# A change to a kernel

A Trainium2 kernel in raw Bass. Each change is traced through the code before it is run; then its result is given, and at the end why.

## The inputs

The reference program's inputs, by name, type and shape:

~~~text
x: float32 [8, 64, 64, 192]
L0_conv_w_q: float32 [192, 24]
L0_conv_w_k: float32 [192, 24]
L0_conv_w_v: float32 [192, 24]
L0_conv_w_o: float32 [24, 192]
L0_conv_gamma: float32 []
L1_conv_norm_w: float32 [192]
L1_conv_norm_b: float32 [192]
L1_conv_sel_w1: float32 [16, 4]
L1_conv_sel_b1: float32 [16]
L1_conv_sel_w2: float32 [4, 16]
L1_conv_sel_b2: float32 [4]
L1_conv_fc1_w: float32 [384, 192]
L1_conv_fc1_b: float32 [384]
L1_conv_conv_w: float32 [384, 1, 3]
L1_conv_conv_b: float32 [384]
L1_conv_fc2_w: float32 [192, 384]
L1_conv_fc2_b: float32 [192]
~~~

## The kernel

This version passes the check below. Parts that the changes do not touch are left out, as marked.

~~~python
import concourse.bass as bass
from concourse import mybir
from contextlib import ExitStack
F32 = mybir.dt.float32
F32R = mybir.dt.float32r
I32 = mybir.dt.int32
ALU = mybir.AluOpType
ACT = mybir.ActivationFunctionType
AX = mybir.AxisListType
P = 128
B, HH, WW, C = 8, 64, 64, 192
L = HH * WW
HC = C // 2
D = C // 8
DIN = 2 * C
M1 = DIN // P
CH = 512
NCH = L // CH
TC = CH // P
NT = L // P
G = 32
WARM = 4
RW = CH // WW
NQ = NT // WARM
PS_SLOTS = 8
LN_EPS = 1e-5
OW = C + 1
QT = 4
AHEAD = 5 * QT
PAIRS = NT * QT
N_STEPS = 15
N_SETUP = 7 + M1 + 2 + 2 + 1
N_DIR = 17
def conv_seq_two_layers(nc, x, wqkv, wo, gamma, nwb, nwc, nbc, nb0, sw1, sb1, sw2, sb2,
                        fc1, fc1b, cw, cb, fc2, fc2b, consts, out):
    ctx = ExitStack()
    with ctx:
        def sb(name, shape, dt=F32):
            return ctx.enter_context(nc.sbuf_tensor(name, shape, dt))
        def sem(name):
            return ctx.enter_context(nc.semaphore(name))
# ... lines 42 to 45 left out
        WQKV = sb("WQKV", [HC, 2, 3 * G])
        WO = sb("WO", [P, OW])
        gam = sb("gam", [P, 1])
        NWB = sb("NWB", [P, C])
        NWC = sb("NWC", [HC, 2])
        NBC = sb("NBC", [HC, 2])
# ... lines 52 to 54 left out
        CW = sb("CW", [P, M1, 3])
        CB = sb("CB", [P, M1])
# ... lines 57 to 62 left out
        RANK = sb("RANK", [1, 4])
        nbm = sb("nbm", [P, 1])
        XL = sb("XL", [P, 2, TC, C])
        XTC = sb("XTC", [HC, 2, 2, CH])
        QA = sb("QA", [P, L], F32R)
        KA = sb("KA", [P, L], F32R)
        VT = sb("VT", [G, 2, CH])
        V = sb("V", [P, NT, G])
        QC = sb("QC", [P, 5 * P], F32R)
        MP = sb("MP", [P, 5, QT])
        NM = sb("NM", [P, TC])
        PE_ = sb("PE_", [P, PS_SLOTS, CH])
        PVS = sb("PVS", [P, CH])
        XR = sb("XR", [P, TC, C])
        RS = sb("RS", [P, 2])
        X1 = sb("X1", [P, NT, C])
        ST = sb("ST", [P, TC, 6])
        CST = sb("CST", [P, 5, TC])
        TMP = sb("TMP", [P, 6, TC])
        nmr = sb("nmr", [P, TC])
        rstd = sb("rstd", [P, TC])
        XN = sb("XN", [P, TC, C])
        GW = sb("GW", [P, TC, C])
        GS = sb("GS", [P, NT])
        GG = sb("GG", [P, NT])
        DV = sb("DV", [P, NT])
        SA = sb("SA", [P, 2])
        XNT = sb("XNT", [HC, 2, L])
        HB = sb("HB", [P, 2, M1, CH + 2])
        T = sb("T", [P, 2, M1, CH])
        SC = sb("SC", [1, 4])
        HID = sb("HID", [1, 16])
        LG = sb("LG", [1, 4, 16])
        LO = sb("LO", [1, 4])
        MX = sb("MX", [1, 1])
        EQ = sb("EQ", [1, 4])
        DF = sb("DF", [1, 1])
        DI = sb("DI", [1, 1], I32)
        PS = ctx.enter_context(nc.psum_tensor("PS", [P, 8, CH], F32))
# ... lines 102 to 111 left out
        high_done = sem("high_done")
        low_done = sem("low_done")
        vt_done = sem("vt_done")
        v_ready = sem("v_ready")
        vzero = sem("vzero")
        parts_copied = [sem(f"parts_copied{i}") for i in range(NCH // 2)]
        q5_loaded = sem("q5_loaded")
        qt_loaded = [sem(f"qt_loaded{k}") for k in range(4)]
        s1_done = sem("s1_done")
        max_done = sem("max_done")
        nm_ready = sem("nm_ready")
        m4_moved = sem("m4_moved")
        mrow_done = sem("mrow_done")
        qm_ready = sem("qm_ready")
        s2_done = sem("s2_done")
        exp_done = sem("exp_done")
        pv_done = sem("pv_done")
        pvs_ready = sem("pvs_ready")
        xr_loaded = sem("xr_loaded")
        o_done = sem("o_done")
        rs_ready = sem("rs_ready")
        x1_ready = sem("x1_ready")
        bn_done = sem("bn_done")
        pool_step = sem("pool_step")
# ... lines 136 to 141 left out
        xnt_a = sem("xnt_a")
# ... lines 143 to 165 left out
            (CB[:, :], cb), (W2[:, :, :], fc2), (B2[:, :], fc2b), (SW1[:, :, :], sw1), (SB1[:, :], sb1),
            (SW2[:, :, :], sw2), (SB2[:, :], sb2), (RANK[:, :], consts[3, 0:1, 0:4]),
        ]
        NW = len(loads)
        def score_bank(j, t):
            return (4, 5, 0, 1)[t % 4] if isinstance(j, int) and j == NCH - 1 else 4 + t % 2
        def carry(engine):
            engine.sem_inc(carried, 1)
        @block.sync
        def _(sp):
            for dst, src in loads:
                sp.dma_start(dst, src).then_inc(wload, 16)
            def chunk_of(tensor, b, c):
                return tensor[bass.ds(b, 1), :, bass.ds(c * TC, TC), :].rearrange("a p i c -> (a p) i c")
            def load_x(n, c):
                sp.wait_ge(xt_done, n * NCH + (c + 1))
                carry(sp)
                sp.dma_start(XL[:, c % 2], chunk_of(x_t, n, c)).then_inc(xl_loaded[c % 2], 16)
            def copy_parts(n, i):
                sp.wait_ge(low_done, n * NCH + (2 * i + 4))
                carry(sp)
                cols = slice(i * 2 * CH, (i + 1) * 2 * CH)
                for dst, g, s in ((QA, 1, 0), (QA, 3, 2), (KA, 2, 0), (KA, 3, 1)):
                    sp.dma_start(dst[g * G:(g + 1) * G, cols].bitcast(F32),
                                 dst[s * G:(s + 1) * G, cols].bitcast(F32)).then_inc(parts_copied[i], 16)
            def first_tiles(n):
                sp.wait_ge(parts_copied[0], n * 64 + 64)
                sp.dma_start(QC[:, :].bitcast(F32), QA[:, 0:5 * P].bitcast(F32)).then_inc(q5_loaded, 16)
            def prepare(n):
                for c in range(2, NCH):
                    load_x(n, c)
                    if c % 2 == 0 and c >= 4:
                        copy_parts(n, c // 2 - 2)
                    if c == 5:
                        first_tiles(n)
                for i in (NCH // 2 - 2, NCH // 2 - 1):
                    copy_parts(n, i)
            def load_query(tile, k, tiles=1):
                sp.dma_start(QC[:, k * P:(k + tiles) * P].bitcast(F32),
                             QA[:, bass.ds(tile * P, tiles * P)].bitcast(F32)).then_inc(qt_loaded[k], 16)
            def first_window(b):
                sp.wait_ge(s1_done, b * PAIRS + AHEAD)
                for t in range(5, 9):
                    load_query(t, t % 4)
            def residual(b, j):
                sp.wait_ge(x1_ready, b * (2 * NCH) + j * 2 + 2)
                sp.dma_start(XR[:, :, :], chunk_of(x_t, b, j)).then_inc(xr_loaded, 16)
            def attend(b, j, tiles):
                for k in range(tiles):
                    sp.wait_ge(s1_done, b * PAIRS + j * (4 * QT) + (AHEAD + (k + 1) * QT))
                    load_query(j * 4 + (9 + k), (k + 1) % 4)
                    if k == 1:
                        residual(b, j)
                if tiles < 2:
                    residual(b, j)
            def attention(b):
                with sp.Fori(0, NCH - 3) as j:
                    attend(b, j, 4)
                attend(b, NCH - 3, 3)
                attend(b, NCH - 2, 0)
                attend(b, NCH - 1, 0)
            def store(b, c):
                sp.wait_ge(out_ready, b * NCH + c + 2)
                sp.dma_start(chunk_of(out_t, b, c), X1[:, bass.ds(c * TC, TC), :]).then_inc(stored, 16)
            load_x(0, 0)
            load_x(0, 1)
            prepare(0)
            first_window(0)
            with sp.Fori(0, B - 1) as b:
                attention(b)
                load_x(b + 1, 0)
# ... lines 237 to 244 left out
            with sp.Fori(0, NCH) as c:
                store(B - 1, c)
            sp.wait_ge(stored, 16 * NCH * B + 16)
        @block.gpsimd
        def _(pool):
# ... lines 250 to 256 left out
            def statistics(b, c):
                n = b * (NCH * N_STEPS) + c * N_STEPS
                step = [0]
                def op(*parts):
                    for out, x, y, how in parts:
                        step[0] += 1
                        pool.tensor_tensor(out, x, y, how).then_inc(pool_step, 1)
                    pool.wait_ge(pool_step, n + step[0])
                pool.wait_ge(bn_done, b * (2 * NCH) + c * 2 + 2)
                pool.wait_ge(xn_ready, b * NT + c * TC + 1)
                msum, mdiff, vsum, a, y, w = (TMP[:, k, :] for k in range(6))
                op((mdiff, ST[:, :, 1], ST[:, :, 4], ALU.subtract), (vsum, ST[:, :, 2], ST[:, :, 5], ALU.add))
# ... lines 269 to 278 left out
            def weigh(b, c):
                pool.wait_ge(xn_ready, b * NT + c * TC + (TC + 1))
                pool.wait_ge(gs_ready, b * NCH + c + 1)
                pool.tensor_tensor(GW[:, :, :], XN[:, :, :], NWB[:, :].unsqueeze(1).broadcast_to([P, TC, C]),
                                   ALU.mult).then_inc(gw_ready, 1)
                xv = X1[:, bass.ds(c * TC, TC), :]
                pool.tensor_tensor(xv, xv, B2[:, :].unsqueeze(1).broadcast_to([P, TC, C]), ALU.add).then_inc(x1b_ready, 1)
            def attention(b):
                with pool.Fori(0, NCH - 1) as c:
                    statistics(b, c)
                    weigh(b, c)
# ... lines 290 to 297 left out
        def _(act):
# ... lines 299 to 303 left out
            def copy_xt(n, c):
                act.wait_ge(xt_done, n * NCH + (c + 3))
                act.wait_ge(proj_done, n * NCH + (c + 1))
                nc.scalar.activation(XTC[:, c % 2, 0, :], PS[0:HC, 2 * (c % 2), :], ACT.Copy).then_inc(xtc_a, 1)
            def high_parts(n, c):
                act.wait_ge(proj_done, n * NCH + (c + 3))
                cols = slice(c * CH, (c + 1) * CH)
                nc.scalar.activation(VT[:, c % 2, :], PS[2 * G:3 * G, 4 + c % 2, :], ACT.Copy)
                nc.scalar.activation(QA[0:G, cols], PS[0:G, 4 + c % 2, :], ACT.Copy)
                nc.scalar.activation(KA[G:2 * G, cols], PS[G:2 * G, 4 + c % 2, :], ACT.Copy).then_inc(high_done, 1)
            def copy_sums(b, j):
                act.wait_ge(pv_done, b * (NCH * NQ) + j * NQ + (NQ + 2))
                act.wait_ge(o_done, b * (2 * NCH) + j * 2 + 2)
                nc.scalar.activation(PVS[:, :], PS[:, 6, :], ACT.Copy).then_inc(pvs_ready, 1)
            def copy_xnt(b, c, k):
                act.wait_ge(xnt_done, b * (2 * NCH) + c * 2 + (k + 3))
                nc.scalar.activation(XNT[:, k, bass.ds(c * CH, CH)], PS[0:HC, 7, :], ACT.Copy).then_inc(xnt_a, 1)
            def normalise(b, j, t):
                if t == 0:
                    act.wait_ge(rstd_ready, b * NCH + j + 2)
                    act.wait_ge(xnt_done, b * (2 * NCH) + j * 2 + 2)
                    act.wait_ge(gw_ready, b * NCH + j + 1)
                nc.scalar.activation(XN[:, t, :], X1[:, bass.ds(j * TC + t, 1), :].rearrange("p a c -> p (a c)"),
                                     ACT.Identity, bias=nmr[:, t:t + 1], scale=rstd[:, t:t + 1]).then_inc(xn_ready, 1)
            def turn(b, n):
                if b is not None:
                    copy_sums(b, NCH - 1)
                if n is not None:
                    copy_xt(n, 0)
                for c in range(NCH):
                    if n is not None:
                        if c < NCH - 1:
                            copy_xt(n, c + 1)
                        high_parts(n, c)
                    if b is not None:
                        if c == 3:
                            for t in range(TC):
                                normalise(b, NCH - 1, t)
                        if c in (4, 5):
                            copy_xnt(b, NCH - 1, c - 4)
            def maximum_row(b, j):
                act.wait_ge(mrow_done, b * NCH + j + 1)
                nc.scalar.activation(QA[0:1, bass.ds(j * CH, CH)], PS[0:1, 7, :], ACT.Copy).then_inc(qm_ready, 1)
            def attend(b, j, with_max, with_out):
                for t in range(NT):
                    if t % WARM == 0:
                        act.wait_ge(pv_done, b * (NCH * NQ) + j * NQ + (t // WARM + 1))
                    act.wait_ge(s2_done, b * (NCH * NT) + j * NT + (t + 1))
                    nc.scalar.activation(PE_[:, t % PS_SLOTS, :], PS[:, score_bank(j, t), :], ACT.Exp).then_inc(exp_done, 1)
                    if with_out:
                        if t == 3:
                            copy_sums(b, j - 1)
                        if t in range(17, 17 + TC):
                            normalise(b, j - 1, t - 17)
                        if t in (22, 26):
                            copy_xnt(b, j - 1, 0 if t == 22 else 1)
                    if with_max and t == 30:
                        maximum_row(b, j + 1)
            def attention(b):
                maximum_row(b, 0)
                attend(b, 0, True, False)
                with act.Fori(1, NCH - 1) as j:
                    attend(b, j, True, True)
                attend(b, NCH - 1, False, True)
            def hidden_chunk(b, c, s):
                act.wait_ge(conv_done, b * NCH + c + 1)
                for m in range(M1):
                    act.wait_ge(fc1_done, b * (NCH * M1) + c * M1 + (m + 1))
                    nc.scalar.activation(HB[:, s, m, 1:CH + 1], PS[:, 3 + m, :], ACT.Identity,
                                         bias=FB1[:, m:m + 1]).then_inc(h_ready, 1)
            def middle_tap(b, c, s):
                act.wait_ge(fc2_done, b * (2 * NCH) + c * 2 + 2)
                act.wait_ge(h_ready, b * (NCH * M1) + c * M1 + 2 * M1)
                for m in range(M1):
                    ins = nc.scalar.activation(T[:, s, m, :], HB[:, s, m, 1:CH + 1], ACT.Identity,
                                               bias=CB[:, m:m + 1], scale=CW[:, m, 1:2])
                ins.then_inc(mid_ready, 1)
            def gelu(b, c, s):
                act.wait_ge(conv_done, b * NCH + c + 3)
                nc.scalar.activation(T[:, s], T[:, s], ACT.Gelu).then_inc(gelu_done, 1)
            def feed_forward(b):
                hidden_chunk(b, 0, 0)
                middle_tap(b, 0, 0)
                hidden_chunk(b, 1, 1)
                with act.Fori(0, NCH // 2 - 1) as i:
                    for u in range(2):
                        gelu(b, i * 2 + u, u)
                        middle_tap(b, i * 2 + (u + 1), 1 - u)
                        hidden_chunk(b, i * 2 + (u + 2), u)
                gelu(b, NCH - 2, 0)
                middle_tap(b, NCH - 1, 1)
                gelu(b, NCH - 1, 1)
# ... lines 396 to 404 left out
        def _(dve):
            dve.wait_ge(wload, 16 * NW)
            nc.vector.tensor_scalar(WO[:, 0:C], WO[:, 0:C], gam[:, 0:1], None, ALU.mult).then_inc(setup, 1)
            nc.vector.tensor_reduce(nbm[:, :], NB0[:, :], AX.X, ALU.add).then_inc(wprep, 1)
            dve.wait_ge(wprep, 1)
            nc.vector.tensor_scalar(nbm[:, :], nbm[:, :], 1.0 / C, None, ALU.mult).then_inc(setup, 1)
            dve.wait_ge(wb1, 1)
            for k in range(2):
                nc.vector.tensor_scalar(W1[:, k, :], W1[:, k, :], NWC[:, k:k + 1], None, ALU.mult).then_inc(setup, 1)
            dve.sem_inc(setup, 1)
            dve.wait_ge(setup, N_SETUP)
            def copy_xt(n, c):
                dve.wait_ge(xt_done, n * NCH + (c + 3))
                dve.wait_ge(proj_done, n * NCH + (c + 1))
                nc.vector.tensor_copy(XTC[:, c % 2, 1, :], PS[0:HC, 2 * (c % 2) + 1, :]).then_inc(xtc_v, 1)
            def low_parts(n, c):
                cols = slice(c * CH, (c + 1) * CH)
                dve.wait_ge(high_done, n * NCH + (c + 1))
                nc.vector.tensor_tensor(QA[2 * G:3 * G, cols], PS[0:G, 4 + c % 2, :], QA[0:G, cols].bitcast(F32),
                                        ALU.subtract)
                nc.vector.scalar_tensor_tensor(KA[0:G, cols], PS[G:2 * G, 4 + c % 2, :], ident[G:2 * G, G:G + 1],
                                               KA[G:2 * G, cols].bitcast(F32), ALU.add, ALU.subtract).then_inc(low_done, 1)
            def copy_v(n, c):
                dve.wait_ge(vt_done, n * NCH + (c + 1))
                nc.vector.tensor_copy(V[:, c * TC:(c + 1) * TC, 0:D],
                                      PS[:, 6, 0:TC * G].rearrange("p (t e) -> p t e", e=G)[:, :, 0:D]).then_inc(v_ready, 1)
            def take_max(b, unit, tile, quarter, bank):
                dve.wait_ge(s1_done, b * PAIRS + unit + 1)
                if isinstance(quarter, int):
                    where = MP[:, tile, quarter:quarter + 1]
                else:
                    where = MP[:, tile, bass.ds(quarter, 1)]
                nc.vector.tensor_reduce(where, PS[:, bank:bank + 2, :], AX.XY, ALU.max).then_inc(max_done, 1)
            def join_max(b, j, units):
                dve.wait_ge(max_done, b * PAIRS + units + 2)
                nc.vector.tensor_reduce(NM[:, :], MP[:, 0:TC, :], AX.X, ALU.max, negate=True).then_inc(nm_ready, 1)
            def add_layer0(b, j, h):
                n = b * (2 * NCH) + j * 2
                if h == 0:
                    dve.wait_ge(xr_loaded, b * (16 * NCH) + j * 16 + 16)
                    dve.wait_ge(stored, b * (16 * NCH) + 16)
                dve.wait_ge(o_done, n + (h + 3))
                ov = PS[:, 7, 0:2 * OW].rearrange("p (t c) -> p t c", c=OW)
                nc.vector.reciprocal(RS[:, :], ov[:, :, C]).then_inc(rs_ready, 1)
                dve.wait_ge(rs_ready, n + (h + 1))
                for t in range(2):
                    ins = nc.vector.scalar_tensor_tensor(
                        X1[:, bass.ds(j * TC + (2 * h + t), 1), :].rearrange("p a c -> p (a c)"),
                        ov[:, t, 0:C], RS[:, t:t + 1], XR[:, 2 * h + t, :], ALU.mult, ALU.add)
                ins.then_inc(x1_ready, 1)
            def token_statistics(b, j, h):
                if h == 0:
                    dve.wait_ge(rstd_ready, b * NCH + j + 1)
                dve.wait_ge(x1_ready, b * (2 * NCH) + j * 2 + (h + 3))
                carry(dve)
                for t in range(2):
                    ins = nc.vector.bn_stats(ST[:, 2 * h + t, :],
                                             X1[:, bass.ds(j * TC + (2 * h + t), 1), :].rearrange("p a c -> p (a c)"))
                ins.then_inc(bn_done, 1)
            def sum_weighted(b, j):
                dve.wait_ge(gw_ready, b * NCH + j + 2)
                nc.vector.tensor_reduce(GS[:, bass.ds(j * TC, TC)], GW[:, :, :], AX.X, ALU.add).then_inc(gs_ready, 1)
            def attend(b, j, units, with_out):
                for u in range(max(units, 1)):
                    if u < units:
                        take_max(b, j * (4 * QT) + (AHEAD + u), (u // QT + 1) % 4, u % QT, 2 * (u % 2))
                    if with_out:
                        if u == 2 or units == 0:
                            add_layer0(b, j - 1, 0)
                        if u == 3 or units == 0:
                            token_statistics(b, j - 1, 0)
                        if u == 4 or units == 0:
                            add_layer0(b, j - 1, 1)
                            token_statistics(b, j - 1, 1)
                        if u == min(14, units - 1) or units == 0:
                            sum_weighted(b, j - 1)
                    if u == 3 * QT - 1:
                        join_max(b, j + 1, j * (4 * QT) + (AHEAD + 3 * QT))
                        dve.wait_ge(nm_ready, b * NCH + j + 2)
            def attention(b):
                attend(b, 0, 4 * QT, False)
                with dve.Fori(1, NCH - 2) as j:
                    attend(b, j, 4 * QT, True)
                attend(b, NCH - 2, 3 * QT, True)
                attend(b, NCH - 1, 0, True)
            step = [0]
            def link(b, ins):
                step[0] += 1
                ins.then_inc(dir_step, 1)
                dve.wait_ge(dir_step, b * N_DIR + step[0])
            def gradient_input(b):
                dve.wait_ge(gs_ready, b * NCH + (NCH + 1))
                nc.vector.tensor_scalar(GG[:, :], GS[:, :], 1.0 / C, nbm[:, 0:1], ALU.mult, ALU.add).then_inc(g_ready, 1)
            def gradient_sums(b):
                step[0] = 0
                dve.wait_ge(diff_done, b + 1)
                link(b, nc.vector.tensor_copy(DV[:, :], PS[:, 7, NT:2 * NT]))
                link(b, nc.vector.tensor_tensor(DV[:, 0:NT - 1], PS[:, 7, NT + 1:2 * NT], DV[:, 0:NT - 1], ALU.subtract))
                link(b, nc.vector.tensor_reduce(SA[:, 0:1], PS[:, 7, 0:NT], AX.X, ALU.add, apply_absolute_value=True))
                link(b, nc.vector.tensor_reduce(SA[:, 1:2], DV[:, 0:NT - 1], AX.X, ALU.add, apply_absolute_value=True))
                dve.sem_inc(sa_ready, 1)
# ... lines 506 to 525 left out
            def turn(b, n):
                if n is not None:
                    copy_xt(n, 0)
                for c in range(NCH):
                    if n is not None:
                        if c < NCH - 1:
                            copy_xt(n, c + 1)
                        low_parts(n, c)
                        if c >= 1:
                            copy_v(n, c - 1)
                    if b is not None:
                        if c in (0, 1):
                            add_layer0(b, NCH - 1, c)
                            token_statistics(b, NCH - 1, c)
                        if c == 5:
                            sum_weighted(b, NCH - 1)
                            gradient_input(b)
                        if c == 6:
                            gradient_sums(b)
                        if c == 7:
                            choose_direction(b)
                if n is not None:
                    copy_v(n, NCH - 1)
            def halos(b, c, s):
                dve.wait_ge(h_ready, b * (NCH * M1) + c * M1 + 2 * M1)
                nc.vector.tensor_copy(HB[:, 1 - s, :, CH + 1:CH + 2], HB[:, s, :, 1:2])
                nc.vector.tensor_copy(HB[:, s, :, 0:1], HB[:, 1 - s, :, CH:CH + 1]).then_inc(halo, 1)
                dve.wait_ge(halo, b * (NCH + 1) + c + 1)
            def first_tap(b, c, s):
                dve.wait_ge(mid_ready, b * NCH + c + 1)
                for m in range(M1):
                    ins = nc.vector.scalar_tensor_tensor(T[:, s, m, :], HB[:, s, m, 0:CH], CW[:, m, 0:1], T[:, s, m, :],
                                                         ALU.mult, ALU.add)
                ins.then_inc(tap, 1)
            def last_tap(b, c, s):
                dve.wait_ge(tap, b * NCH + c + 1)
                for m in range(M1):
                    ins = nc.vector.scalar_tensor_tensor(T[:, s, m, :], HB[:, s, m, 2:CH + 2], CW[:, m, 2:3], T[:, s, m, :],
                                                         ALU.mult, ALU.add)
                ins.then_inc(conv_done, 1)
            def add_layer1(b, c):
                dve.wait_ge(x1b_ready, b * NCH + c + 1)
                for h in range(2):
                    dve.wait_ge(fc2_done, b * (2 * NCH) + c * 2 + (h + 5))
                    xv = X1[:, bass.ds(c * TC + 2 * h, 2), :]
                    ins = nc.vector.tensor_tensor(xv, PS[:, 6 + h, 0:2 * C].rearrange("p (t c) -> p t c", c=C), xv, ALU.add)
                ins.then_inc(out_ready, 1)
            def ahead(n, quarter, tiles):
                if n is not None:
                    for k in tiles:
                        take_max(n, quarter * 5 + k, k, quarter, 0)
            def end_ahead(n):
                if n is not None:
                    join_max(n, 0, AHEAD)
                    dve.wait_ge(nm_ready, n * NCH + 1)
                    nc.vector.tensor_copy(MP[:, 0, :], MP[:, 4, :]).then_inc(m4_moved, 1)
                    dve.wait_ge(m4_moved, n + 1)
            def feed_forward(b, n):
                nc.vector.memset(HB[:, 0, :, 0:1], 0.0).then_inc(halo, 1)
                ahead(n, 0, (0, 1, 2, 3, 4))
                halos(b, 1, 1)
                first_tap(b, 0, 0)
                last_tap(b, 0, 0)
                with dve.Fori(0, NCH // 2 - 1) as i:
                    for u in range(2):
                        ahead(n, i + 1, (0,) if u == 0 else (3,))
                        halos(b, i * 2 + (u + 2), u)
                        first_tap(b, i * 2 + (u + 1), 1 - u)
                        ahead(n, i + 1, (1,) if u == 0 else (4,))
                        last_tap(b, i * 2 + (u + 1), 1 - u)
                        ahead(n, i + 1, (2,) if u == 0 else ())
                        add_layer1(b, i * 2 + u)
                end_ahead(n)
                nc.vector.memset(HB[:, 1, :, CH + 1:CH + 2], 0.0).then_inc(halo, 1)
                dve.wait_ge(halo, b * (NCH + 1) + NCH + 1)
                first_tap(b, NCH - 1, 1)
                last_tap(b, NCH - 1, 1)
                add_layer1(b, NCH - 2)
                add_layer1(b, NCH - 1)
            turn(None, 0)
            for q in range(QT):
                ahead(0, q, range(5))
            end_ahead(0)
            with dve.Fori(0, B - 1) as b:
                attention(b)
                turn(b, b + 1)
                feed_forward(b, b + 1)
            attention(B - 1)
            turn(B - 1, None)
            feed_forward(B - 1, None)
        @block.tensor
        def _(pe):
# ... lines 618 to 648 left out
            def v_by_key(n, c):
                pe.wait_ge(high_done, n * NCH + (c + 1))
                pe.wait_ge(v_ready, n * NCH + (c + 1))
                for t in range(TC):
                    ins = nc.tensor.matmul(PS[:, 6, t * G:(t + 1) * G], VT[:, c % 2, t * P:(t + 1) * P],
                                           ident[0:G, 0:G], start=True, stop=True)
                ins.then_inc(vt_done, 1)
            def scores_for_max(b, unit, slot, quarter, bank, free):
                pe.wait_ge(max_done, b * PAIRS + unit + free)
                for h in range(2):
                    if isinstance(quarter, int):
                        keys = KA[:, (2 * quarter + h) * CH:(2 * quarter + h + 1) * CH]
                    else:
                        keys = KA[:, bass.ds(quarter * (2 * CH) + h * CH, CH)]
                    ins = nc.tensor.matmul(PS[:, bank + h, :], QC[:, slot * P:(slot + 1) * P], keys, start=True, stop=True)
                ins.then_inc(s1_done, 1)
            def maximum_row(b, j):
                pe.wait_ge(nm_ready, b * NCH + j + 1)
                for t in range(TC):
                    ins = nc.tensor.transpose(PS[0:1, 7, t * P:(t + 1) * P], NM[:, t:t + 1], ident[:, :])
                ins.then_inc(mrow_done, 1)
            def output_projection(b, j, h):
                if h == 0:
                    pe.wait_ge(pvs_ready, b * NCH + j + 2)
                pe.wait_ge(x1_ready, b * (2 * NCH) + j * 2 + (h + 2))
                for t in range(2):
                    ins = nc.tensor.matmul(PS[:, 7, t * OW:(t + 1) * OW], PVS[:, (2 * h + t) * P:(2 * h + t + 1) * P],
                                           WO[:, :], start=True, stop=True)
                ins.then_inc(o_done, 1)
            def transpose_xn(b, j, k):
                if k == 0:
                    pe.wait_ge(x1_ready, b * (2 * NCH) + j * 2 + 4)
                    pe.wait_ge(xn_ready, b * NT + j * TC + (TC + 1))
                else:
                    pe.wait_ge(xnt_a, b * (2 * NCH) + j * 2 + 1)
                for t in range(TC):
                    ins = nc.tensor.transpose(PS[0:HC, 7, t * P:(t + 1) * P], XN[:, t, k * HC:(k + 1) * HC], ident[:, :])
                ins.then_inc(xnt_done, 1)
            def sums_quad(b, j, q):
                pe.wait_ge(exp_done, b * (NCH * NT) + j * NT + (WARM * q + WARM + 2))
                if q == 0:
                    pe.wait_ge(pvs_ready, b * NCH + j + 1)
                for g in range(WARM):
                    t = WARM * q + g
                    ins = nc.tensor.matmul(PS[g * G:(g + 1) * G, 6, :], V[:, t, :], PE_[:, t % PS_SLOTS, :],
                                           start=(q == 0), stop=(q == NQ - 1))
                ins.then_inc(pv_done, 1)
            def attend(b, j, units, with_out):
                pe.wait_ge(qm_ready, b * NCH + j + 1)
                def maxima(u):
                    if u < units:
                        if u % QT == 0:
                            slot = (u // QT + 1) % 4
                            per = 7 if slot else 6
                            pe.wait_ge(qt_loaded[slot], b * (16 * per) + j * 16 + 16)
                        scores_for_max(b, j * (4 * QT) + (AHEAD + u), (u // QT + 1) % 4, u % QT, 2 * (u % 2), 1)
                for q in range(NQ):
                    for g in range(WARM):
                        t = WARM * q + g
                        if units or t < 2:
                            pe.wait_ge(exp_done, b * (NCH * NT) + j * NT + (t + 1))
                        elif t < 4:
                            pe.wait_ge(max_done, b * PAIRS + (PAIRS + 2))
                        else:
                            pe.wait_ge(exp_done, b * (NCH * NT) + j * NT + (t - 1))
                        nc.tensor.matmul(PS[:, score_bank(j, t), :], KA[:, t * P:(t + 1) * P], QA[:, bass.ds(j * CH, CH)],
                                         start=True, stop=True).then_inc(s2_done, 1)
                        if g == 1:
                            maxima(2 * q)
                            if with_out and q in (1, 2):
                                output_projection(b, j - 1, q - 1)
                            if with_out and q in (5, 6):
                                transpose_xn(b, j - 1, q - 5)
                            if q == NQ - 1 and units:
                                if with_out:
                                    pe.wait_ge(xnt_a, b * (2 * NCH) + j * 2)
                                maximum_row(b, j + 1)
                            maxima(2 * q + 1)
                    if q >= 1:
                        sums_quad(b, j, q - 1)
                    elif with_out:
                        sums_quad(b, j - 1, NQ - 1)
            def attention(b):
                pe.wait_ge(v_ready, b * NCH + (NCH + 1))
                maximum_row(b, 0)
                attend(b, 0, 4 * QT, False)
                with pe.Fori(1, NCH - 2) as j:
                    attend(b, j, 4 * QT, True)
                attend(b, NCH - 2, 3 * QT, True)
                attend(b, NCH - 1, 0, True)
                sums_quad(b, NCH - 1, NQ - 1)
            def turn(b, n):
                if n is not None:
                    transpose_x(n, 0)
                for c in range(NCH):
                    if n is not None:
                        if c < NCH - 1:
                            transpose_x(n, c + 1)
                        project(n, c)
                        if c >= 1:
                            v_by_key(n, c - 1)
                    if b is not None:
                        if c in (0, 1):
                            output_projection(b, NCH - 1, c)
                        if c in (4, 5):
                            transpose_xn(b, NCH - 1, c - 4)
                        if c == 6:
                            pe.wait_ge(g_ready, b + 1)
                            pe.wait_ge(xnt_a, b * (2 * NCH) + 2 * NCH)
                            nc.tensor.matmul(PS[:, 7, 0:NT], wdiff[:, :], GG[:, :], start=True, stop=True)
                            nc.tensor.matmul(PS[:, 7, NT:2 * NT], swap[:, :], GG[:, :],
                                             start=True, stop=True).then_inc(diff_done, 1)
                        if c == 7:
                            pe.wait_ge(sa_ready, b + 1)
                            nc.tensor.matmul(PS[:, 7, 0:2], mean_w[:, :], SA[:, :], start=True, stop=True).then_inc(mean_done, 1)
                if n is not None:
                    v_by_key(n, NCH - 1)
            def feed_forward(b, n):
                if n is not None:
                    pe.wait_ge(xtc_a, n * NCH + (NCH + 2))
                    pe.wait_ge(xtc_v, n * NCH + (NCH + 2))
                    pe.wait_ge(low_done, n * NCH + (NCH + 2))
                    pe.wait_ge(v_ready, n * NCH + (NCH + 1))
                pe.wait_ge(dir_ready, b * 2 + 2)
                carry(pe)
                direction = pe.value_load(DI[0:1, 0:1], min_val=0, max_val=15)
                def ahead(quarter, tiles):
                    if n is not None:
                        for k in tiles:
                            scores_for_max(n, quarter * 5 + k, k, quarter, 0, 2)
                def hidden(c):
                    def products(view, place, apart=False):
                        for m in range(M1):
                            pe.wait_ge(h_ready, b * (NCH * M1) + c * M1 + (m + 1))
                            if apart:
                                carry(pe)
                            for k in range(2):
                                ins = nc.tensor.matmul(place(m), W1[:, k, m * P:(m + 1) * P], view(k),
                                                       start=(k == 0), stop=(k == 1))
                            ins.then_inc(fc1_done, 1)
                    def bank(m):
                        return PS[:, 3 + m, :]
                    def columns(first):
                        return lambda k: XNT[:, k, :].rearrange("p (h w) -> p w h", w=WW)[:, bass.ds(first, RW), :]
                    with pe.If(direction >= 8):
                        products(lambda k: XNT[:, k, bass.ds(c * CH, CH)], bank)
                    with pe.Else():
                        with pe.If(direction >= 2):
                            products(columns(c * RW), bank)
                        with pe.Else():
                            products(columns((NCH - 1 - c) * RW),
                                     lambda m: bank(m).rearrange("p (w h) -> p w h", h=HH)[:, ::-1, :], True)
                        pe.nop()
                    pe.nop()
                def project_out(c, s, between=()):
                    pe.wait_ge(gelu_done, b * NCH + c + 1)
                    pe.wait_ge(out_ready, b * NCH + c + 1)
                    for h in range(2):
                        for t in range(2):
                            for m in range(M1):
                                ins = nc.tensor.matmul(PS[:, 6 + h, t * C:(t + 1) * C],
                                                       T[:, s, m, (2 * h + t) * P:(2 * h + t + 1) * P], W2[:, m, :],
                                                       start=(m == 0), stop=(m == M1 - 1))
                        ins.then_inc(fc2_done, 1)
                        if h < len(between):
                            ahead(*between[h])
                hidden(0)
                if n is not None:
                    for copied in parts_copied:
                        pe.wait_ge(copied, n * 64 + 64)
                    pe.wait_ge(q5_loaded, n * 16 + 16)
                ahead(0, (0, 1, 2))
                hidden(1)
                ahead(0, (3, 4))
                with pe.Fori(0, NCH // 2 - 1) as i:
                    hidden(i * 2 + 2)
                    ahead(i + 1, (0,))
                    project_out(i * 2, 0, ((i + 1, (1,)), (i + 1, (2,))))
                    hidden(i * 2 + 3)
                    ahead(i + 1, (3,))
                    project_out(i * 2 + 1, 1, ((i + 1, (4,)),))
                project_out(NCH - 2, 0)
                project_out(NCH - 1, 1)
                pe.wait_ge(out_ready, b * NCH + (NCH + 1))
                pe.wait_ge(h_ready, b * (NCH * M1) + (NCH * M1 + M1))
            turn(None, 0)
            pe.wait_ge(xtc_a, NCH + 2)
            pe.wait_ge(xtc_v, NCH + 2)
            for copied in parts_copied:
                pe.wait_ge(copied, 64)
            pe.wait_ge(q5_loaded, 16)
            for q in range(QT):
                for k in range(5):
                    scores_for_max(0, q * 5 + k, k, q, 0, 2)
            with pe.Fori(0, B - 1) as b:
                attention(b)
                turn(b, b + 1)
                feed_forward(b, b + 1)
            attention(B - 1)
            turn(B - 1, None)
            feed_forward(B - 1, None)
def kernel(**inputs):
    import numpy as np
# ... lines 852 to 854 left out
    def halves(w):
        return np.ascontiguousarray(w.reshape(2, HC, -1).transpose(1, 0, 2))
    def tiles(w):
        return np.ascontiguousarray(w.reshape(M1, P, -1).transpose(1, 0, 2))
    def rows(w):
        return np.ascontiguousarray(np.broadcast_to(w.reshape(1, -1), (P, w.size)))
# ... lines 861 to 886 left out
    for name, v in arrays.items():
        v = np.ascontiguousarray(v)
        given[f"in_{name}"] = v
        args[name] = nc.dram_tensor(f"in_{name}", v.shape, mybir.dt.from_np(v.dtype), kind="ExternalInput").ap()
    out = nc.dram_tensor("out_x", (B, L, C), F32, kind="ExternalOutput").ap()
# ... lines 892 to 895 left out
~~~

## The check

Each version is built for the chip and then run in the instruction-level simulator with its race detector on. The run must end, and the outputs must be finite and agree with the reference within bounds. A version can fail by a data race, a semaphore race, a deadlock, NaN or inf, wrong values, a read of memory that it has not written, or a refusal by the build. The simulator fills memory that was never written with NaN and refuses most reads of bytes that still belong to an earlier tile.

## Change 1, to the kernel above

~~~diff
--- before.py
+++ after.py
@@ -26,7 +26,8 @@
 LN_EPS = 1e-5
 OW = C + 1
 QT = 4
-AHEAD = 5 * QT
+FIRST = TC + 2
+AHEAD = FIRST * QT
 PAIRS = NT * QT
 N_STEPS = 15
 N_SETUP = 7 + M1 + 2 + 2 + 1
@@ -68,8 +69,8 @@
         KA = sb("KA", [P, L], F32R)
         VT = sb("VT", [G, 2, CH])
         V = sb("V", [P, NT, G])
-        QC = sb("QC", [P, 5 * P], F32R)
-        MP = sb("MP", [P, 5, QT])
+        QC = sb("QC", [P, FIRST * P], F32R)
+        MP = sb("MP", [P, FIRST, QT])
         NM = sb("NM", [P, TC])
         PE_ = sb("PE_", [P, PS_SLOTS, CH])
         PVS = sb("PVS", [P, CH])
@@ -115,12 +116,12 @@
         v_ready = sem("v_ready")
         vzero = sem("vzero")
         parts_copied = [sem(f"parts_copied{i}") for i in range(NCH // 2)]
-        q5_loaded = sem("q5_loaded")
+        first_loaded = sem("first_loaded")
         qt_loaded = [sem(f"qt_loaded{k}") for k in range(4)]
         s1_done = sem("s1_done")
         max_done = sem("max_done")
         nm_ready = sem("nm_ready")
-        m4_moved = sem("m4_moved")
+        early_moved = sem("early_moved")
         mrow_done = sem("mrow_done")
         qm_ready = sem("qm_ready")
         s2_done = sem("s2_done")
@@ -169,6 +170,8 @@
         NW = len(loads)
         def score_bank(j, t):
             return (4, 5, 0, 1)[t % 4] if isinstance(j, int) and j == NCH - 1 else 4 + t % 2
+        def ahead_bank(quarter, k):
+            return (0, 2, 0, 6, 0, 6)[k] if isinstance(quarter, int) and quarter == 0 else 0
         def carry(engine):
             engine.sem_inc(carried, 1)
         @block.sync
@@ -190,7 +193,7 @@
                                  dst[s * G:(s + 1) * G, cols].bitcast(F32)).then_inc(parts_copied[i], 16)
             def first_tiles(n):
                 sp.wait_ge(parts_copied[0], n * 64 + 64)
-                sp.dma_start(QC[:, :].bitcast(F32), QA[:, 0:5 * P].bitcast(F32)).then_inc(q5_loaded, 16)
+                sp.dma_start(QC[:, :].bitcast(F32), QA[:, 0:FIRST * P].bitcast(F32)).then_inc(first_loaded, 16)
             def prepare(n):
                 for c in range(2, NCH):
                     load_x(n, c)
@@ -205,7 +208,7 @@
                              QA[:, bass.ds(tile * P, tiles * P)].bitcast(F32)).then_inc(qt_loaded[k], 16)
             def first_window(b):
                 sp.wait_ge(s1_done, b * PAIRS + AHEAD)
-                for t in range(5, 9):
+                for t in range(FIRST, FIRST + 4):
                     load_query(t, t % 4)
             def residual(b, j):
                 sp.wait_ge(x1_ready, b * (2 * NCH) + j * 2 + 2)
@@ -213,7 +216,7 @@
             def attend(b, j, tiles):
                 for k in range(tiles):
                     sp.wait_ge(s1_done, b * PAIRS + j * (4 * QT) + (AHEAD + (k + 1) * QT))
-                    load_query(j * 4 + (9 + k), (k + 1) % 4)
+                    load_query(j * 4 + (FIRST + 4 + k), (FIRST + k) % 4)
                     if k == 1:
                         residual(b, j)
                 if tiles < 2:
@@ -221,7 +224,7 @@
             def attention(b):
                 with sp.Fori(0, NCH - 3) as j:
                     attend(b, j, 4)
-                attend(b, NCH - 3, 3)
+                attend(b, NCH - 3, 2)
                 attend(b, NCH - 2, 0)
                 attend(b, NCH - 1, 0)
             def store(b, c):
@@ -353,11 +356,11 @@
                     if with_out:
                         if t == 3:
                             copy_sums(b, j - 1)
-                        if t in range(17, 17 + TC):
-                            normalise(b, j - 1, t - 17)
-                        if t in (22, 26):
-                            copy_xnt(b, j - 1, 0 if t == 22 else 1)
-                    if with_max and t == 30:
+                        if t in (17, 19, 21, 23):
+                            normalise(b, j - 1, (t - 17) // 2)
+                        if t in (26, 30):
+                            copy_xnt(b, j - 1, 0 if t == 26 else 1)
+                    if with_max and t == 22:
                         maximum_row(b, j + 1)
             def attention(b):
                 maximum_row(b, 0)
@@ -467,7 +470,7 @@
             def attend(b, j, units, with_out):
                 for u in range(max(units, 1)):
                     if u < units:
-                        take_max(b, j * (4 * QT) + (AHEAD + u), (u // QT + 1) % 4, u % QT, 2 * (u % 2))
+                        take_max(b, j * (4 * QT) + (AHEAD + u), (u // QT + FIRST) % 4, u % QT, 2 * (u % 2))
                     if with_out:
                         if u == 2 or units == 0:
                             add_layer0(b, j - 1, 0)
@@ -475,17 +478,18 @@
                             token_statistics(b, j - 1, 0)
                         if u == 4 or units == 0:
                             add_layer0(b, j - 1, 1)
+                        if u == 5 or units == 0:
                             token_statistics(b, j - 1, 1)
-                        if u == min(14, units - 1) or units == 0:
-                            sum_weighted(b, j - 1)
-                    if u == 3 * QT - 1:
-                        join_max(b, j + 1, j * (4 * QT) + (AHEAD + 3 * QT))
+                    if u == 2 * QT - 1:
+                        join_max(b, j + 1, j * (4 * QT) + (AHEAD + 2 * QT))
                         dve.wait_ge(nm_ready, b * NCH + j + 2)
+                    if with_out and (u == min(14, units - 1) or units == 0):
+                        sum_weighted(b, j - 1)
             def attention(b):
                 attend(b, 0, 4 * QT, False)
                 with dve.Fori(1, NCH - 2) as j:
                     attend(b, j, 4 * QT, True)
-                attend(b, NCH - 2, 3 * QT, True)
+                attend(b, NCH - 2, 2 * QT, True)
                 attend(b, NCH - 1, 0, True)
             step = [0]
             def link(b, ins):
@@ -573,27 +577,27 @@
             def ahead(n, quarter, tiles):
                 if n is not None:
                     for k in tiles:
-                        take_max(n, quarter * 5 + k, k, quarter, 0)
+                        take_max(n, quarter * FIRST + k, k, quarter, ahead_bank(quarter, k))
             def end_ahead(n):
                 if n is not None:
                     join_max(n, 0, AHEAD)
                     dve.wait_ge(nm_ready, n * NCH + 1)
-                    nc.vector.tensor_copy(MP[:, 0, :], MP[:, 4, :]).then_inc(m4_moved, 1)
-                    dve.wait_ge(m4_moved, n + 1)
+                    nc.vector.tensor_copy(MP[:, 0:FIRST - TC, :], MP[:, TC:FIRST, :]).then_inc(early_moved, 1)
+                    dve.wait_ge(early_moved, n + 1)
             def feed_forward(b, n):
                 nc.vector.memset(HB[:, 0, :, 0:1], 0.0).then_inc(halo, 1)
-                ahead(n, 0, (0, 1, 2, 3, 4))
+                ahead(n, 0, range(FIRST))
                 halos(b, 1, 1)
                 first_tap(b, 0, 0)
                 last_tap(b, 0, 0)
                 with dve.Fori(0, NCH // 2 - 1) as i:
                     for u in range(2):
-                        ahead(n, i + 1, (0,) if u == 0 else (3,))
+                        ahead(n, i + 1, (3 * u,))
                         halos(b, i * 2 + (u + 2), u)
                         first_tap(b, i * 2 + (u + 1), 1 - u)
-                        ahead(n, i + 1, (1,) if u == 0 else (4,))
+                        ahead(n, i + 1, (3 * u + 1,))
                         last_tap(b, i * 2 + (u + 1), 1 - u)
-                        ahead(n, i + 1, (2,) if u == 0 else ())
+                        ahead(n, i + 1, (3 * u + 2,))
                         add_layer1(b, i * 2 + u)
                 end_ahead(n)
                 nc.vector.memset(HB[:, 1, :, CH + 1:CH + 2], 0.0).then_inc(halo, 1)
@@ -604,7 +608,7 @@
                 add_layer1(b, NCH - 1)
             turn(None, 0)
             for q in range(QT):
-                ahead(0, q, range(5))
+                ahead(0, q, range(FIRST))
             end_ahead(0)
             with dve.Fori(0, B - 1) as b:
                 attention(b)
@@ -662,6 +666,10 @@
                         keys = KA[:, bass.ds(quarter * (2 * CH) + h * CH, CH)]
                     ins = nc.tensor.matmul(PS[:, bank + h, :], QC[:, slot * P:(slot + 1) * P], keys, start=True, stop=True)
                 ins.then_inc(s1_done, 1)
+            def scores_ahead(n, quarter, tiles):
+                for k in tiles:
+                    scores_for_max(n, quarter * FIRST + k, k, quarter, ahead_bank(quarter, k),
+                                   1 if isinstance(quarter, int) and quarter == 0 else 2)
             def maximum_row(b, j):
                 pe.wait_ge(nm_ready, b * NCH + j + 1)
                 for t in range(TC):
@@ -670,6 +678,7 @@
             def output_projection(b, j, h):
                 if h == 0:
                     pe.wait_ge(pvs_ready, b * NCH + j + 2)
+                    pe.wait_ge(xnt_a, b * (2 * NCH) + j * 2)
                 pe.wait_ge(x1_ready, b * (2 * NCH) + j * 2 + (h + 2))
                 for t in range(2):
                     ins = nc.tensor.matmul(PS[:, 7, t * OW:(t + 1) * OW], PVS[:, (2 * h + t) * P:(2 * h + t + 1) * P],
@@ -678,6 +687,10 @@
             def transpose_xn(b, j, k):
                 if k == 0:
                     pe.wait_ge(x1_ready, b * (2 * NCH) + j * 2 + 4)
+                    if isinstance(j, int):
+                        pe.wait_ge(qm_ready, b * NCH + NCH)
+                    else:
+                        pe.wait_ge(qm_ready, b * NCH + j + 3)
                     pe.wait_ge(xn_ready, b * NT + j * TC + (TC + 1))
                 else:
                     pe.wait_ge(xnt_a, b * (2 * NCH) + j * 2 + 1)
@@ -697,11 +710,10 @@
                 pe.wait_ge(qm_ready, b * NCH + j + 1)
                 def maxima(u):
                     if u < units:
+                        slot = (u // QT + FIRST) % 4
                         if u % QT == 0:
-                            slot = (u // QT + 1) % 4
-                            per = 7 if slot else 6
-                            pe.wait_ge(qt_loaded[slot], b * (16 * per) + j * 16 + 16)
-                        scores_for_max(b, j * (4 * QT) + (AHEAD + u), (u // QT + 1) % 4, u % QT, 2 * (u % 2), 1)
+                            pe.wait_ge(qt_loaded[slot], b * (16 * len(range(FIRST + u // QT, NT, 4))) + j * 16 + 16)
+                        scores_for_max(b, j * (4 * QT) + (AHEAD + u), slot, u % QT, 2 * (u % 2), 1)
                 for q in range(NQ):
                     for g in range(WARM):
                         t = WARM * q + g
@@ -717,12 +729,12 @@
                             maxima(2 * q)
                             if with_out and q in (1, 2):
                                 output_projection(b, j - 1, q - 1)
-                            if with_out and q in (5, 6):
-                                transpose_xn(b, j - 1, q - 5)
-                            if q == NQ - 1 and units:
+                            if q == 5 and units:
                                 if with_out:
-                                    pe.wait_ge(xnt_a, b * (2 * NCH) + j * 2)
+                                    pe.wait_ge(x1_ready, b * (2 * NCH) + j * 2 + 2)
                                 maximum_row(b, j + 1)
+                            if with_out and q in (6, 7):
+                                transpose_xn(b, j - 1, q - 6)
                             maxima(2 * q + 1)
                     if q >= 1:
                         sums_quad(b, j, q - 1)
@@ -734,7 +746,7 @@
                 attend(b, 0, 4 * QT, False)
                 with pe.Fori(1, NCH - 2) as j:
                     attend(b, j, 4 * QT, True)
-                attend(b, NCH - 2, 3 * QT, True)
+                attend(b, NCH - 2, 2 * QT, True)
                 attend(b, NCH - 1, 0, True)
                 sums_quad(b, NCH - 1, NQ - 1)
             def turn(b, n):
@@ -768,14 +780,16 @@
                     pe.wait_ge(xtc_a, n * NCH + (NCH + 2))
                     pe.wait_ge(xtc_v, n * NCH + (NCH + 2))
                     pe.wait_ge(low_done, n * NCH + (NCH + 2))
+                    pe.wait_ge(parts_copied[0], n * 64 + 64)
+                    pe.wait_ge(first_loaded, n * 16 + 16)
+                    scores_ahead(n, 0, (0, 1))
                     pe.wait_ge(v_ready, n * NCH + (NCH + 1))
                 pe.wait_ge(dir_ready, b * 2 + 2)
                 carry(pe)
                 direction = pe.value_load(DI[0:1, 0:1], min_val=0, max_val=15)
                 def ahead(quarter, tiles):
                     if n is not None:
-                        for k in tiles:
-                            scores_for_max(n, quarter * 5 + k, k, quarter, 0, 2)
+                        scores_ahead(n, quarter, tiles)
                 def hidden(c):
                     def products(view, place, apart=False):
                         for m in range(M1):
@@ -812,21 +826,23 @@
                         ins.then_inc(fc2_done, 1)
                         if h < len(between):
                             ahead(*between[h])
+                if n is not None:
+                    pe.wait_ge(max_done, n * PAIRS + (2 + 2))
                 hidden(0)
+                ahead(0, (2, 3))
+                hidden(1)
+                ahead(0, (4, 5))
                 if n is not None:
-                    for copied in parts_copied:
+                    for copied in parts_copied[1:]:
                         pe.wait_ge(copied, n * 64 + 64)
-                    pe.wait_ge(q5_loaded, n * 16 + 16)
-                ahead(0, (0, 1, 2))
-                hidden(1)
-                ahead(0, (3, 4))
+                        carry(pe)
                 with pe.Fori(0, NCH // 2 - 1) as i:
                     hidden(i * 2 + 2)
                     ahead(i + 1, (0,))
                     project_out(i * 2, 0, ((i + 1, (1,)), (i + 1, (2,))))
                     hidden(i * 2 + 3)
                     ahead(i + 1, (3,))
-                    project_out(i * 2 + 1, 1, ((i + 1, (4,)),))
+                    project_out(i * 2 + 1, 1, ((i + 1, (4,)), (i + 1, (5,))))
                 project_out(NCH - 2, 0)
                 project_out(NCH - 1, 1)
                 pe.wait_ge(out_ready, b * NCH + (NCH + 1))
@@ -834,12 +850,11 @@
             turn(None, 0)
             pe.wait_ge(xtc_a, NCH + 2)
             pe.wait_ge(xtc_v, NCH + 2)
-            for copied in parts_copied:
-                pe.wait_ge(copied, 64)
-            pe.wait_ge(q5_loaded, 16)
+            pe.wait_ge(v_ready, NCH + 1)
+            pe.wait_ge(first_loaded, 16)
             for q in range(QT):
-                for k in range(5):
-                    scores_for_max(0, q * 5 + k, k, q, 0, 2)
+                pe.wait_ge(parts_copied[q], 64)
+                scores_ahead(0, q, range(FIRST))
             with pe.Fori(0, B - 1) as b:
                 attention(b)
                 turn(b, b + 1)
~~~

### Trace

1. Hunks in order.
- Constants: FIRST = 6, so AHEAD goes 20→24. PAIRS stays 128.
- QC becomes 768 columns, MP becomes [P,6,4].
- `first_loaded` and `early_moved` replace two semaphores. `ahead_bank` is new.
- SP: `first_tiles` 768 columns, window tiles 6..9, loads at j*4+10+k, last partial attend 3→2.
- ACT: normalise at t=17,19,21,23; `copy_xnt` at 26 and 30; `maximum_row` at 22.
- DVE: slots (u//4+6)%4, second statistics at u=5, join at u=7, `sum_weighted` after it, units 3*QT→2*QT, two MP rows moved, ahead k=0..5.
- PE: `scores_ahead`, new waits on xnt_a, qm_ready and x1_ready, maximum row at q=5, transposes at q=6,7, early units 0 and 1, max_done wait before `hidden(0)`, parts_copied split, startup waits.

2. Unit count. Ahead gives 24, j=0..5 give 96, j=6 gives 8: 128 = PAIRS. In the ahead loop, unit 6*quarter+k runs to 3*6+5=23, in the same order on PE (k=0; 1,2; 3; 4,5) and on DVE (0,1,2,3,4,5).

3. Query loads. `first_window` puts tiles 6,7,8,9 in slots 2,3,0,1. SP j=0 waits s1_done 28 and loads tile 10 into slot 2, whose units 24..27 are then done. j=4,k=3 loads tile 29 into slot 1; attend(5,2) loads 30 and 31 into slots 2 and 3. Loads per batch are 7,7,6,6 for slots 2,3,0,1, equal to `len(range(FIRST + u // QT, NT, 4))`. At j=6 the wait is 7*16 on slots 2 and 3. `residual` at k==1 still runs once in the two-tile call.

4. Does `first_tiles` read QA columns not yet copied? It reads 0:768; parts_copied[0] covers 0:1024, with 4*16=64 per batch. It closes. ACT later writes QA row 0 for block j+1, tiles 4j+4..4j+7. Those loads were waited for by PE through qt_loaded (tiles 4 and 5, read by `first_tiles`, through first_loaded) before the units feeding nm_ready, mrow_done and then ACT, so that order holds.

5. MP and NM. end_ahead joins rows 0..3 after max_done n*128+26 (the passing waits imply a base of 2), waits nm_ready, then copies rows 4:6 to 0:2 and waits early_moved. The two ranges do not overlap. In attend 0, u=0..7 fill rows 2 and 3; the join at u=7 waits for 24+8 units and then nm_ready before u=8 overwrites row 0. At j=6 the join count is 96+24+8=128. PE has finished reading the old NM because it passed qm_ready j+1 before these units.

6. Bank 7 in attend(J). Order: output projections q=1,2; maximum row q=5; transposes q=6,7.
- Projection: waits xnt_a b*16+2(J-1), so both copies of row J-2 are out. J=1 waits b*16, all of the previous batch.
- Maximum row: waits x1_ready b*16+2J+2, with base 2 both halves of row J-1 are added.
- Transpose: waits qm_ready (J-1)+3=J+2, exactly the copy of maximum row J+1. J=6 has j=5, an int, waiting 8=5+3; J=7 and the turn also wait 8, already reached.
- Second transpose: waits xnt_a 2j+1. Each handover is guarded by a completion semaphore, so no bank collision of the kind the Trainium skill's PSUM page describes.

7. Could the new order lock? PE at q=5 has issued u=10, which needs takes through u=8. DVE's join at u=7 depends on no later PE instruction. Its earlier work needs projection 0 (issued after unit 2) and projection 1 (after unit 4), which match u=2 and u=4. ACT blocks at t=22 for mrow_done; PE issued that row after t=21's scores and needs only DVE for it. Transpose 0 comes after scores t=25 and needs normalise at t=23, reachable. ACT at t=26 needs transpose 0, issued before scores 26. Transpose 1 follows scores 29 and needs that copy; ACT takes it at t=30. No cycle.

8. At J=6, min(14,7)=7 puts `sum_weighted(5)` right where the join is. Would it hold back the maximum row? The join is issued and waited for first, so PE q=5 proceeds, ACT reaches t=23, Pool weighs, and the sum follows. At J=7, units=0 runs both adds, both statistics, then the sum.

9. Ahead banks. Units 0..5 sit at 0,2,0,6,0,6, each a pair, with free=1.
- Unit 0 waits 128n+1. That permits one unfinished take, but attend(7) already waited b*128+130. Banks 0..3 are released by xtc_a and xtc_v at NCH+2.
- Unit 1 takes banks 2,3; `hidden(0)` writes 3. The new wait `n * PAIRS + (2 + 2)` shows takes 0 and 1 complete.
- Unit 2 (bank 0) needs take 0. Unit 3 (6,7) follows v_ready and dir_ready; bank 7's last direction read lies in choose_direction, left out, but DVE runs takes 0 and 1 after it and PE waits for them too.
- Unit 4 waits 128n+5, three takes, including unit 2. Unit 5 waits 128n+6, four takes, including unit 3.
- Unit 6 is free=2, bank 0, and waits for all six takes; it precedes `project_out(0)`, which writes 6 and 7. For n=None no unit exists.

10. Early units' inputs. KA columns 0:1024 need parts_copied[0], waited at n*64+64; QC needs first_loaded n*16+16. Both depend on turn work finished earlier. Later quarters use parts_copied[1:], waited before the Fori; startup waits parts_copied[q] for each q. SP lines 237-244 are left out, but the passing PE needed every part before the first project_out, so stores cannot precede prepare. Startup bank 6 has v_ready NCH+1; DVE produced it after its setup wait. The `carried` users are partly left out; only increments are added.

11. Feed-forward cycle? PE's k=5 comes after fc2 half 1 of project_out(2i+1), before the next hidden. It needs take k=4, which on DVE follows first_tap(2i+2); that needs middle_tap with fc2_done of project_out(2i), already issued. Take 5 precedes add_layer1(2i+1), whose fc2 half is issued before unit 5. Good. DVE's six initial takes need hidden(0) and hidden(1) only, which depend on ACT chunk 0 and not on halos.

12. Space and legality: QC grows 512 bytes and MP 16 per partition. The large printed buffers sum to about 168 KB against the skill's roughly 208 KiB usable; weights add some KB. PS[:,6:8] is within eight banks, and each matmul still fills one bank.

13. Forecast: no fault found. The riskiest new access is unit 1 in bank 3 ahead of `hidden(0)`, closed by the max_done wait at n*PAIRS+4; next is unit 3 in banks 6 and 7, closed by v_ready, dir_ready and the takes. The version is expected to pass, with residual doubt over the left-out lines.

Verdict before the run: it passes the check (chance of passing: 88 in 100).

### Result

The version passed the check.

## Why change 1 passed

A near version deadlocked:

~~~text
DeadlockException: Deadlock detected!
simulate(): machine quiescent with 15 timeline(s) still parked — deadlock:
  Core 0: PL waits for ACT, ACT waits for PE, PE waits for DVE, DVE waits for PL.
  The program has branches, so an instruction said to be still to come may never run.
  Core 0: PL is stuck at I-7324 (FusedRegOps, just before kernel.py:285): xn_ready (Sem142) is 24 and must be >= 25. ACT I-1169 (Activation, kernel.py:329) adds 1 on each pass of its loop, and ACT is stuck in that loop at I-1210; 23 more instructions would add to it.
[cut]
~~~

From that version to this one:

~~~diff
--- before.py
+++ after.py
@@ -481,9 +481,9 @@
                         if u == 5 or units == 0:
                             token_statistics(b, j - 1, 1)
-                        if u == min(14, units - 1) or units == 0:
-                            sum_weighted(b, j - 1)
                     if u == 2 * QT - 1:
                         join_max(b, j + 1, j * (4 * QT) + (AHEAD + 2 * QT))
                         dve.wait_ge(nm_ready, b * NCH + j + 2)
+                    if with_out and (u == min(14, units - 1) or units == 0):
+                        sum_weighted(b, j - 1)
             def attention(b):
                 attend(b, 0, 4 * QT, False)
~~~

The place most easily broken is `attend(b, NCH - 2, 2 * QT, True)` on DVE. Its `units` is 8, so `min(14, units - 1)` is 7, the same `u` as the join at `2 * QT - 1`. There `join_max` and its `nm_ready` wait now come first, and `sum_weighted(b, j - 1)` follows.

The near version had them the other way round. At j = 6, `sum_weighted(b, 5)` waits for `gw_ready`, which Pool's `weigh` of c = 5 raises only after `xn_ready` reaches 5*4+5 = 25 in batch 0. The message shows 24: the base of 1, 20 from chunks 0 to 4, and 3 from t = 17, 19 and 21. The fourth `normalise` sits at t = 23. ACT stops before it, at t = 22, waiting for `s2_done`: PE stands in `maximum_row(b, j + 1)`, ahead of that tile's scores. PE waits for `nm_ready`, which DVE's join would raise. That is the printed ring PL, ACT, PE, DVE; the message gives only PL's semaphore, so the other three are likely.

For j = 1 to 5 the sum falls at u = 14, after the join at 7, so neither order locks. The deciding rule comes from the code: each queue runs its waits in program order, and the join must not stand behind a wait that its own result feeds.

The trace in hindsight. The forecast was right. Step 8 decided it: it asked whether `sum_weighted(5)` at u = 7 could hold back the maximum row, and closed that on the order join first, which the near version's deadlock confirms. Step 7 is false for j = 6: "PE at q=5 has issued u=10". There `units` is 8, so units stop at u = 7 and `maxima(10)` issues nothing; its statement holds for j = 0 to 5. The counts rechecked in steps 2, 3, 5, 6 and 9 agree with the code. Step 9 (`choose_direction`), step 10 (SP lines) and step 12 (weights) rested partly on left-out lines; the pass settles the build's space and the simulated order, not the chip, which was not run.

To carry over. When a join is moved earlier or a block's unit count shrinks, recompute clamped positions such as `min(14, units - 1)` in the shortest block, and check that no wait now standing before the join needs that join's own result through the other engines.
